# A change to a kernel

A Trainium2 kernel in Tile for eight cores. Each change is traced through the code before it is run; then its result is given, and at the end why.

## The inputs

From the reference program:

~~~python
kernel_name = 'mk_decoder_preln_d1_seqx_r4_9e4102'
~~~

The reference program's inputs, by name, type and shape, before any split over the cores:

~~~text
x: bfloat16 [4, 512, 512]
ctx_2048: bfloat16 [4, 512, 512]
L0_attn_W_qkv: bfloat16 [8192, 512]
L0_attn_W_z: bfloat16 [4096, 512]
L0_attn_W_b: bfloat16 [32, 512]
L0_attn_W_a: bfloat16 [32, 512]
L0_attn_conv_w: bfloat16 [8192, 1, 4]
L0_attn_dt_bias: bfloat16 [32]
L0_attn_A_log: bfloat16 [32]
L0_attn_norm_w: bfloat16 [128]
L0_attn_W_out: bfloat16 [512, 4096]
L0_ffn_w1: bfloat16 [2048, 512]
L0_ffn_w2: bfloat16 [512, 2048]
~~~

## The kernel

This version passes the check below. Parts that the changes do not touch are left out, as marked.

~~~python
import concourse.bass as bass
from concourse import mybir
F32 = mybir.dt.float32
BF = mybir.dt.bfloat16
F16 = mybir.dt.float16
I32 = mybir.dt.int32
ET = mybir.EngineType
AF = mybir.ActivationFunctionType
ALU = mybir.AluOpType
AX = mybir.AxisListType
PSUM = bass.MemoryType.PSUM
DRAM = bass.MemoryType.DRAM
# ... lines 13 to 32 left out
def bc(ap, axis, n):
    u = ap.unsqueeze(axis)
    sh = list(u.shape)
    sh[axis] = n
    return u.broadcast_to(sh)
def kernel(tc, ins, outs):
# ... lines 39 to 44 left out
    V, A, P, G, S = nc.vector, nc.scalar, nc.tensor, nc.gpsimd, nc.sync
    from contextlib import ExitStack
    with ExitStack() as st:
        cst = st.enter_context(tc.tile_pool(name="cst", bufs=1))
        fx = st.enter_context(tc.tile_pool(name="fx", bufs=1))
        ov = st.enter_context(tc.tile_pool(name="ov", bufs=1))
        ps_pool = st.enter_context(tc.tile_pool(name="ps", bufs=8, space=PSUM))
        dr = st.enter_context(tc.tile_pool(name="dr", bufs=1, space=DRAM))
        def ps(shape, dt=F32):
            return ps_pool.tile(shape, dt, tag="ps", name="ps")
# ... lines 55 to 79 left out
        vecs = cst.tile([1, 32], BF, name="vecs")
# ... lines 81 to 88 left out
        nwc = cst.tile([128, 1], BF, name="nwc")
# ... lines 90 to 98 left out
        WoT = fx.tile([128, 16, 512], BF, name="WoT")
        S.dma_start_transpose(out=WoT[:], in_=Wo[:, :])
        ident = cst.tile([128, 128], BF, name="ident")
        G.memset(ident[:], 0.0)
        G.affine_select(out=ident[:], in_=ident[:], compare_op=ALU.not_equal, fill=1.0, base=0,
                        pattern=[[-1, 128]], channel_multiplier=1)
        nhalf = cst.tile([128, 4], F32, name="nhalf")
        G.memset(nhalf[:], -0.5)
        istk = cst.tile([128, 64], BF, name="istk")
        G.memset(istk[:], 0.0)
        for j in range(2):
            G.affine_select(out=istk[:], in_=istk[:], compare_op=ALU.not_equal, fill=1.0, base=-64 * j,
                            pattern=[[-1, 64]], channel_multiplier=1)
        istk2 = cst.tile([128, 64], BF, name="istk2")
        G.tensor_scalar(istk2[:], istk[:], 2.0, None, op0=ALU.mult)
        u128 = cst.tile([128, 128], F32, name="u128")
# ... lines 115 to 140 stand in the diff
            G.affine_select(out=sel[:], in_=sel[:], compare_op=ALU.not_equal, fill=1.0, base=-32 * m,
                            pattern=[[-1, 16]], channel_multiplier=1)
        ones = cst.tile([128, 128], BF, name="ones")
        G.memset(ones[:], 1.0)
        small = st.enter_context(tc.tile_pool(name="small", bufs=4))
        def ln_stats(src_list, n):
            mv = small.tile([128, 4, 2], F32, name="mv")
            for i, s_ in enumerate(src_list):
# ... lines 149 to 152 left out
            V.tensor_scalar(ve[:, 0:n], mv[:, 0:n, 1], 1e-5, None, op0=ALU.add)
            rs = small.tile([128, 4], F32, name="rs")
            G.tensor_tensor(rs[:, 0:n], ve[:, 0:n], nhalf[:, 0:n], op=ALU.pow)
            return mv, rs
        def rsqrt_steps(dst, src, np_, n, pool, its):
            xh = pool.tile([128, n], F32, name="rqx", bufs=1)
            t = pool.tile([128, n], F32, name="rqt", bufs=1)
            V.tensor_scalar(dst.bitcast(I32), src.bitcast(I32), -0.5, 1597463007.0, op0=ALU.mult, op1=ALU.add)
            V.tensor_scalar(xh[0:np_, :], src, -0.5, None, op0=ALU.mult)
            for _ in range(its):
                V.tensor_tensor(t[0:np_, :], dst, dst, op=ALU.mult)
                V.tensor_tensor(t[0:np_, :], t[0:np_, :], xh[0:np_, :], op=ALU.mult)
                yield
                V.scalar_tensor_tensor(dst, t[0:np_, :], 1.5, dst, op0=ALU.add, op1=ALU.mult)
# ... lines 167 to 169 left out
        for i in range(4):
            xn = ov.tile([128, 512], BF, name="xn", tag="xn", bufs=2, offset=4096)
            V.tensor_scalar(xn[:], xt[:, i, :], mv[:, i, 0:1], rs[:, i:i + 1], op0=ALU.subtract, op1=ALU.mult)
            pt = ps([128, 4, 128], BF)
            for k in range(4):
                P.transpose(pt[:, k, :], xn[:, k * 128:(k + 1) * 128], ident[:])
            A.activation(hT[:, :, i * 128:(i + 1) * 128], pt[:], AF.Copy)
        pcw = ps([128, 4, 32], BF)
        for k in range(4):
            P.transpose(pcw[:, k, :], cwn[:, k::4], ident[0:32, 0:32])
        wcol = cst.tile([128, 4, 32], BF, name="wcol")
# ... lines 181 to 195 stand in the diff
                for k in range(4):
                    P.matmul(pab[:, tt, :], lhsT=hT[:, k, tt * 128:(tt + 1) * 128], rhs=wabT[:, k, :],
                             start=(k == 0), stop=(k == 3))
            pvec = ps([128, 32])
            P.matmul(pvec[:], lhsT=ones[0:1, :], rhs=vecs[:], start=True, stop=True)
            vbc = cst.tile([128, 32], F32, name="vbc")
            V.tensor_copy(vbc[:, 0:16], pvec[:, 0:16])
            A.activation(vbc[:, 16:32], pvec[:, 16:32], AF.Exp)
            gx = ov.tile([128, 4, 32], F32, name="gx", offset=93952)
            V.tensor_tensor(gx[:, :, 0:16], pab[:, :, 0:16], bc(vbc[:, 0:16], 1, 4), op=ALU.add)
# ... lines 206 to 208 left out
            A.activation(ga[:], ga[:], AF.Exp, scale=-1.0)
            A.activation(ga[:], ga[:], AF.Ln, bias=1.0)
            yield
            spl = ov.tile([128, 4, 32], F32, name="spl", offset=94976)
            V.scalar_tensor_tensor(spl[:], gx[:], 0.0, ga[:], op0=ALU.max, op1=ALU.add)
            V.scalar_tensor_tensor(g[:].rearrange("p (a h) -> p a h", a=4), spl[:, :, 0:16], -1.0,
                                   bc(vbc[:, 16:32], 1, 4), op0=ALU.mult, op1=ALU.mult)
            V.tensor_scalar(lnb[:].rearrange("p (a h) -> p a h", a=4), spl[:, :, 16:32], -1.0, None, op0=ALU.mult)
            yield
            yield
            pGT = ps([16, 512])
# ... lines 220 to 227 stand in the diff
            V.tensor_copy(ghl[0:16, :], gt32[:])
            gr1 = ov.tile([16, 512], F32, name="gr1", offset=80640)
            V.tensor_tensor(gr1[:], gt32[:], ghl[0:16, :], op=ALU.subtract)
            gm16 = ov.tile([16, 512], BF, name="gm16", offset=82688)
            V.tensor_copy(gm16[:], gr1[:])
            V.tensor_copy(ghl[32:48, :], gm16[:])
            V.tensor_tensor(ghl[64:80, :], gr1[:], gm16[:], op=ALU.subtract)
# ... lines 235 to 261 stand in the diff
        wdr = dr.tile([8, 128, 2048], BF, name="wdr")
        def quant(src, np_, n, sc, aoff, toff):
            sm = small.tile([128, 1], F32, name="qsm")
            V.tensor_reduce(sm[0:np_, :], src, axis=AX.X, op=ALU.add, apply_absolute_value=True)
            V.tensor_scalar(sc, sm[0:np_, :], 1.0 / n, 1e-5, op0=ALU.mult, op1=ALU.max)
            th = small.tile([128, 2], F32, name="qth")
            V.tensor_scalar(th[0:np_, 0:1], sc, 0.5, None, op0=ALU.mult)
            V.tensor_scalar(th[0:np_, 1:2], sc, -0.5, None, op0=ALU.mult)
            a = ov.tile([128, n], BF, name="qa%d" % aoff, offset=aoff)
            V.tensor_scalar(a[0:np_, :], src, th[0:np_, 1:2], None, op0=ALU.is_lt)
            t = ov.tile([128, n], BF, name="qt%d" % toff, offset=toff)
            V.scalar_tensor_tensor(t[0:np_, :], src, th[0:np_, 0:1], a[0:np_, :], op0=ALU.is_gt, op1=ALU.subtract)
            V.tensor_scalar(t[0:np_, :], t[0:np_, :], sc, None, op0=ALU.mult)
            return t
        def wquant():
            for a_ in range(2):
# ... lines 278 to 282 left out
                for k in range(4):
                    P.transpose(pt[:, k, :], t[:, k * 128:(k + 1) * 128], ident[:])
                A.activation(pay[:, 0:1024].rearrange("p (k c) -> p k c", k=4)[:, :, a_ * 128:(a_ + 1) * 128], pt[:], AF.Copy)
# ... lines 286 to 291 left out
            for kg in range(4):
                pt = ps([128, 4, 64], BF)
                for kk in range(4):
                    k = kg * 4 + kk
                    P.transpose(pt[:, kk, :], t2[0:64, k * 128:(k + 1) * 128], ident[0:64, 0:64])
                A.activation(pay[:, 1024 + kg * 256:1024 + (kg + 1) * 256].rearrange("p (k c) -> p k c", k=4), pt[:], AF.Copy)
                yield
            S.dma_start(out=pdr[:], in_=pay[:])
            V.tensor_scalar(WoT[:].rearrange("p a b -> p (a b)"), WoT[:].rearrange("p a b -> p (a b)"), nwc[:], None,
# ... lines 301 to 308 stand in the diff
            pp = ps([128, 512])
            for k in range(4):
                P.matmul(pp[:], lhsT=w[:, k, c * 128:(c + 1) * 128], rhs=hT[:, k, :], start=(k == 0), stop=(k == 3))
            pre = ov.tile([128, 516], BF, name="pre", tag="pre", bufs=4, offset=28160)
            G.memset(pre[:, 0:4], 0.0)
            A.activation(pre[:, 4:516], pp[:], AF.Copy)
            dg = ov.tile([128, 4, 128], BF, name="dg", tag="dg", bufs=4, offset=34816)
            (V if dve_dg else G).tensor_tensor(dg[:], bc(ident[:], 1, 4), bc(wcol[:, :, ct], 2, 128), op=ALU.mult)
            res.append((pre, dg))
            yield
        def conv_qk(pre, dg, j, isk, sqs):
# ... lines 320 to 334 stand in the diff
        def qk_stream(isk):
            res, sqs = [], []
            for n in range(8):
                i = (0 if isk else 2) + n // 4
                need(i)
                yield from pre_units(i, n % 4, n + (8 if isk else 0), res, True)
                if n % 4 == 3:
                    need(i + 4)
                if n >= 1:
                    yield from conv_qk(*res[n - 1], n - 1, isk, sqs)
                if n >= 2:
                    norm_qk(*sqs[n - 2])
            yield from conv_qk(*res[7], 7, isk, sqs)
            norm_qk(*sqs[6])
            yield
            yield
            norm_qk(*sqs[7])
        def v_stream():
            res = []
            def conv(h):
                pre, dg = res[h]
                pc = ps([128, 4, 128])
                for tt in range(4):
                    for k in range(4):
                        s0 = tt * 128 + k + 1
                        P.matmul(pc[:, tt, :], lhsT=pre[:, s0:s0 + 128], rhs=dg[:, k, :],
                                 start=(k == 0), stop=(k == 3))
                A.activation(vtok[:, :, h, :], pc[:], AF.Silu)
                yield
            for h in range(16):
                i = 4 + h // 4
                need(i)
                yield from pre_units(i, h % 4, 16 + h, res, False)
                if h % 4 == 3:
                    need(i + 4)
                if h >= 1:
                    yield from conv(h - 1)
            yield from conv(15)
        szh = [None]
        def z_stream():
            szh[0] = ov.tile([128, 16, 512], BF, name="sz", offset=98304)
            for h in range(16):
# ... lines 377 to 383 left out
                A.activation(szh[0][:, h, :], pp[:], AF.Silu)
                yield
        n2 = cst.tile([128, 32], F32, name="n2")
        n1 = cst.tile([128, 32], F32, name="n1")
        ka = cst.tile([128, 32], F32, name="ka")
        ks = cst.tile([128, 64], F32, name="ks")
        skn = cst.tile([128, 64], F32, name="skn")
        q2e = cst.tile([128, 32], F32, name="q2e")
        def knorms():
            k2c = cst.tile([128, 32], F32, name="k2c")
            V.tensor_scalar(k2c[:], kqp[0][:].rearrange("p a b -> p (a b)"), 1e-24, None, op0=ALU.max)
            for _ in rsqrt_steps(n1[:], k2c[:], 128, 32, cst, 3):
                pass
            V.tensor_tensor(n2[:], n1[:], n1[:], op=ALU.mult)
            V.tensor_tensor(ka[:], k2c[:], n1[:], op=ALU.mult)
# ... lines 399 to 491 stand in the diff
                                bc(ks[:, c0:c0 + 8].rearrange("p (j e) -> p j e", e=2), 3, 128), op=ALU.mult)
                yield
        def step(gen):
            try:
                next(gen)
# ... lines 497 to 508 stand in the diff
                b_ = step(kk_) or b_
# ... lines 510 to 515 stand in the diff
            def fill_c():
                yield from qk_stream(False)
# ... lines 518 to 551 stand in the diff
                a_ = step(fill)
                b_ = step(wq)
                c_ = step(sd)
                if not (a_ or b_ or c_):
                    break
        sz = szh[0]
        dump(nc, "Db", Db[:])
        with tc.collective(replica_groups=GRP, shared_outs=[wdr[:]], sems=1) as cc:
            inc = cc.remote_dma_broadcast_einops(wdr[:], pdr[:], remote_sem=cc.sems[0], repeat="R p f -> S R p f")
            cc.wait_inc(cc.sems[0], inc, acquire=[wdr[:]])
        wE = ov.tile([128, 8, 2048], BF, name="wE", offset=0)
        St = [ov.tile([128, 4, 128], BF, name="St%d" % i, offset=38912 + i * 1024) for i in range(4)]
        Sd = [ov.tile([128, 4, 128], BF, name="Sd%d" % i, offset=43008 + i * 1024) for i in range(4)]
        xnA = fx.tile([128, 512], BF, name="xnA")
        xnB = fx.tile([128, 512], BF, name="xnB")
        xns = [xnA, xnB]
        x2s = [ov.tile([128, 512], F32, name="x2_0", offset=73472), ov.tile([128, 512], F32, name="x2_1", offset=36864)]
        og = dr.tile([2, 8, 128, 512], BF, name="og")
# ... lines 570 to 621 stand in the diff
            own = slice(64 * p_, 64 * p_ + 64)
            oth = slice(64 - 64 * p_, 128 - 64 * p_)
# ... lines 624 to 630 stand in the diff
                A.activation(us[:, q * 4:q * 4 + 4, :], sz[:, q * 4:q * 4 + 4, tt * 128:tt * 128 + 128], AF.Square)
                yield
            prs = ps([128, 16])
            for h in range(16):
                P.matmul(prs[:, h:h + 1], lhsT=us[:, h, :], rhs=ones[:, 0:1], start=True, stop=True)
            rr = small.tile([128, 16], F32, name="rr", bufs=1)
            V.scalar_tensor_tensor(rr[:].rearrange("p (j e) -> p j e", e=2), prs[:].rearrange("p (j e) -> p j e", e=2),
                                   1.0 / 128, bc(q2e[:, tt * 8:tt * 8 + 8], 2, 2), op0=ALU.mult, op1=ALU.add)
            rp = small.tile([128, 16], F32, name="rp", bufs=1)
            yield from rsqrt_steps(rp[:], rr[:], 128, 16, small, 2)
            rt = small.tile([128, 16], BF, name="rt", bufs=1)
# ... lines 642 to 644 left out
            P.transpose(prt[:], rt[:], ident[:])
            rb = small.tile([16, 128], BF, name="rb", bufs=1)
            A.activation(rb[:], prt[:], AF.Copy)
            yield
            for q in range(4):
                pb = ps([128, 4, 128])
                for hi in range(4):
                    h = q * 4 + hi
                    P.matmul(pb[:, hi, :], lhsT=ident[0:16, h:h + 1].broadcast_to([16, 128]), rhs=rb[:],
                             start=True, stop=True)
                for jc in range(2):
                    c0 = tt * 128 + jc * 64
                    yv = kq[:, 2 * q:2 * q + 2, tt, :].rearrange("p j (e t) -> p j e t", e=2)
                    V.tensor_tensor(yv[:, :, :, bass.ds(voff[jc ^ p_], 64)],
                                    pb[:, :, jc * 64:jc * 64 + 64].rearrange("p (j e) t -> p j e t", e=2),
                                    sz[:, q * 4:q * 4 + 4, c0:c0 + 64].rearrange("p (j e) t -> p j e t", e=2), op=ALU.mult)
                yield
            pO = ps([128, 512])
            for h in range(16):
                P.matmul(pO[:], lhsT=kq[:, h // 2, tt, (h % 2) * 128:(h % 2) * 128 + 128], rhs=WoT[:, h, :],
# ... lines 665 to 668 left out
            A.activation(snd[own, :], pO[oth, :], AF.Copy)
            V.tensor_tensor(x1[own, :], pO[own, :], xo[own, :], op=ALU.add)
            yield
            ev = vtok[own, 0:2, :, :].rearrange("p a b c -> p (a b c)").rearrange("p (r f) -> p r f", r=8)
            dst = evd[p_][:] if i == 0 else ev
            with tc.collective(replica_groups=GRP, shared_outs=[dst], sems=1) as cc:
                inc = cc.remote_dma_broadcast_einops(dst, snd[own, :], remote_sem=cc.sems[0], repeat="R p f -> S R p f" if i == 0 else "R p f -> S p R f")
                cc.wait_inc(cc.sems[0], inc, acquire=[dst])
# ... lines 677 to 688 left out
        def ctx_load(tt):
            i, p_ = tt // 2, tt % 2
            own = slice(64 * p_, 64 * p_ + 64)
            row = 64 - 64 * p_
            if i == 0:
                cxs[p_] = fx.tile([128, 512], BF, name="cx%d" % p_)
                vTs[p_] = fx.tile([128, 4, 66], BF, name="vT%d" % p_)
            cx, vT = cxs[p_], vTs[p_]
            if i == 0:
                G.memset(cx[row:row + 64, :], 0.0)
                G.memset(cx[row:row + 1, :], 1.0)
            S.dma_start(out=cx[own, :], in_=ctx[0, bass.ds(shalf * 64 + 128 * tt, 64), :])
            yield
            yield
            pt = ps([128, 4, 64], BF)
            for k in range(4):
                P.transpose(pt[:, k, :], cx[own, k * 128:(k + 1) * 128], ident[own, own])
            if i == 0:
                G.memset(vT[:, :, 64:66], 1.0)
            V.tensor_copy(vT[:, :, 0:64], pt[:])
            yield
        def xattn(tt):
# ... lines 711 to 716 left out
            for _ in range(waits[tt]):
# ... lines 718 to 720 left out
            V.tensor_tensor(x1[own, :], x1[own, :], recv[tt], op=ALU.add)
# ... lines 722 to 726 left out
            V.tensor_scalar(ve[own, :], mv[own, 1:2], 1e-5, None, op0=ALU.add)
            rs = small.tile([128, 1], F32, name="xrs")
            G.tensor_tensor(rs[own, :], ve[own, :], nhalf[own, 0:1], op=ALU.pow)
            V.tensor_scalar(xn_[own, :], x1[own, :], mv[own, 0:1], rs[own, :], op0=ALU.subtract, op1=ALU.mult)
# ... lines 731 to 733 left out
            for m in range(4):
                pS = ps([128, 512])
                P.matmul(pS[:], lhsT=xn_[own, m * 128:(m + 1) * 128], rhs=cx[own, :], start=True, stop=True)
                V.reduce_max(mx[:, m:m + 1], pS[:], axis=AX.X)
# ... lines 738 to 741 left out
            pm = ps([128, 512], BF)
            for m in range(4):
                P.transpose(pm[row:row + 1, m * 128:(m + 1) * 128], mxb[:, m:m + 1], ident[:])
            A.activation(xn_[row:row + 1, :], pm[row:row + 1, :], AF.Copy)
            yield
            yield
            eT = ov.tile([128, 4, 512], BF, name="eT", tag="eT", bufs=2, offset=47872)
            for n in range(4):
                pS = ps([128, 512])
                P.matmul(pS[:], lhsT=cx[:, n * 128:(n + 1) * 128], rhs=xn_[:], start=True, stop=True)
                A.activation(eT[:, n, :], pS[:], AF.Exp, scale=0.125)
                yield
            pr = ps([128, 4, 128])
            for m in range(4):
                for n in range(4):
                    P.matmul(pr[:, m, 0:65], lhsT=eT[:, n, m * 128:(m + 1) * 128], rhs=vT[:, n, 0:65],
# ... lines 758 to 764 stand in the diff
            px = ps([128, 512])
            for m in range(4):
                P.matmul(px[own, m * 128:(m + 1) * 128], lhsT=rT[:, m, :], rhs=ident[:], start=True, stop=True)
            V.tensor_tensor(x2s[i][own, :], x1[own, :], px[own, :], op=ALU.add)
            yield
        def ffn(i):
# ... lines 771 to 773 left out
            V.tensor_scalar(xn3[:], x2[:], mv[:, 0, 0:1], rs[:, 0:1], op0=ALU.subtract, op1=ALU.mult)
# ... lines 775 to 785 left out
            V.tensor_scalar(xq[:], xn3[:], sc[:, 1:2], 1536.0, op0=ALU.mult, op1=ALU.add)
            xi = ov.tile([128, 512], BF, name="xi", offset=59136)
            V.tensor_scalar(xi[:], xq[:], -1536.0, 127.0, op0=ALU.add, op1=ALU.min)
            for _ in range(4):
                yield
            pt = ps([128, 4, 128], BF)
            for k in range(4):
                P.transpose(pt[:, k, :], xi[:, k * 128:(k + 1) * 128], ident[:])
            xiT = ov.tile([128, 4, 128], BF, name="xiT", offset=60160)
            A.activation(xiT[:], pt[:], AF.Copy)
# ... lines 796 to 799 left out
            for n in range(4):
# ... lines 801 to 804 left out
                A.activation(gl[:, n * 512:(n + 1) * 512], ph[:],
                             AF.Gelu_apprx_tanh, scale=sc[:, 2:3])
# ... lines 807 to 814 left out
            for n in range(4):
                gq = ov.tile([128, 512], F16, name="gq", tag="gq", bufs=2, offset=65280)
                V.tensor_scalar(gq[:], gl[:, n * 512:(n + 1) * 512], s2[:, 1:2], 1536.0, op0=ALU.mult, op1=ALU.add)
                gi = ov.tile([128, 512], BF, name="gi", tag="gi", bufs=2, offset=67328)
                V.tensor_scalar(gi[:], gq[:], -1536.0, 127.0, op0=ALU.add, op1=ALU.min)
                yield
                pt = ps([128, 4, 128], BF)
                for k in range(4):
                    P.transpose(pt[:, k, :], gi[:, k * 128:(k + 1) * 128], ident[:])
                A.activation(giT[:, n * 4:n * 4 + 4, :], pt[:], AF.Copy)
# ... lines 825 to 832 left out
            V.scalar_tensor_tensor(ob[:], pf[:], s2[:, 2:3], x2[:], op0=ALU.mult, op1=ALU.add)
            yield
            with tc.collective(replica_groups=GRP, shared_outs=[og[i]], sems=1) as cc:
                inc = cc.remote_dma_broadcast_einops(og[i], ob[:], remote_sem=cc.sems[0], repeat="R p f -> S R p f")
                cc.wait_inc(cc.sems[0], inc, acquire=[og[i]])
            for p_ in range(2):
                o = out[:, :, :].rearrange("b (t h p) f -> t b h p f", h=2, p=64)[2 * i + p_]
                S.dma_start(out=o, in_=og[i, :, 64 * p_:64 * p_ + 64, :].rearrange("(b h) p f -> b h p f", h=2))
            yield
        queue = []
# ... lines 843 to 851 stand in the diff
                    if not step(g_):
# ... lines 853 to 890 stand in the diff
            while queue:
                f(1)
            queue.append(seq(wait_units(4), xattn(3)))
            queue.append(ffn(0))
            while queue:
                f(1)
            for _ in ffn(1):
                pass
~~~

## The check

Each version is built for the chip and then run in the instruction-level simulator with its race detector on. The run must end, and the outputs must be finite and agree with the reference within bounds. A version can fail by a data race, a semaphore race, a deadlock, NaN or inf, wrong values, a read of memory that it has not written, or a refusal by the build. The simulator fills memory that was never written with NaN and refuses most reads of bytes that still belong to an earlier tile. Tile gives a tile its slot at its first write; tiles of one tag take their slots in the order in which the code first writes them, while other ready work may be reordered; a deadlock over slots is found when the kernel is built.

## Change 1, to the kernel above

~~~diff
--- before.py
+++ after.py
@@ -115,26 +115,16 @@
         G.memset(u128[:], 1.0)
         G.affine_select(out=u128[:], in_=u128[:], compare_op=ALU.is_ge, fill=0.0, base=0,
                         pattern=[[1, 128]], channel_multiplier=-1)
-        G.memset(u128[0:64, 64:128], 0.0)
-        us128 = cst.tile([128, 128], F32, name="us128")
-        G.tensor_copy(us128[:, 0:64], u128[:, 64:128])
-        G.tensor_copy(us128[:, 64:128], u128[:, 0:64])
-        hj = cst.tile([128, 2, 128], F32, name="hj")
-        G.memset(hj[:], 0.0)
-        G.memset(hj[0:64, 0, :], 1.0)
-        G.memset(hj[64:128, 1, :], 1.0)
-        ch128 = cst.tile([128, 128], F32, name="ch128")
-        G.memset(ch128[:], 0.0)
-        G.memset(ch128[0:64, 0:64], 1.0)
-        G.memset(ch128[64:128, 64:128], 1.0)
-        mask = cst.tile([128, 2, 64], BF, name="mask")
-        G.memset(mask[:], 1.0)
-        for j in range(2):
-            sl = mask[64 * j:64 * j + 64]
-            G.affine_select(out=sl[:, 0, :], in_=sl[:, 0, :], compare_op=ALU.is_gt, fill=0.0, base=0,
-                            pattern=[[1, 64]], channel_multiplier=-1)
-            G.affine_select(out=sl[:, 1, :], in_=sl[:, 1, :], compare_op=ALU.is_ge, fill=0.0, base=0,
-                            pattern=[[1, 64]], channel_multiplier=-1)
+        onesf = cst.tile([128, 128], F32, name="onesf")
+        G.memset(onesf[:], 1.0)
+        strict = cst.tile([128, 128], BF, name="strict")
+        G.memset(strict[:], 1.0)
+        G.affine_select(out=strict[:], in_=strict[:], compare_op=ALU.is_gt, fill=0.0, base=0,
+                        pattern=[[1, 128]], channel_multiplier=-1)
+        low = cst.tile([128, 128], BF, name="low")
+        G.memset(low[:], 0.0)
+        G.affine_select(out=low[:], in_=low[:], compare_op=ALU.is_ge, fill=-30000.0, base=0,
+                        pattern=[[1, 128]], channel_multiplier=-1)
         sel = cst.tile([80, 16], BF, name="sel")
         G.memset(sel[:], 0.0)
         for m in range(3):
@@ -181,15 +171,16 @@
         V.tensor_copy(wcol[:], pcw[:])
         g = cst.tile([128, 64], F32, name="g")
         lnb = cst.tile([128, 64], F32, name="lnb")
-        Gc = cst.tile([128, 5, 64], F32, name="Gc")
+        Gc = cst.tile([128, 2, 64], F32, name="Gc")
         ghl = cst.tile([80, 512], BF, name="ghl")
         G.memset(ghl[:], 0.0)
-        eg = cst.tile([128, 2, 64], F32, name="eg")
-        egc = cst.tile([128, 2, 64], F32, name="egc")
+        eg = cst.tile([128, 64], F32, name="eg")
+        egc = cst.tile([128, 64], F32, name="egc")
+        gsl = cst.tile([128, 64], F32, name="gsl")
         ksl = cst.tile([128, 64], F32, name="ksl")
         kse = cst.tile([128, 64], F32, name="kse")
-        Db = ov.tile([128, 4, 16, 64], BF, name="Db", offset=47872)
-        dtm = ov.tile([128, 8, 8, 64], F32, name="dtm", offset=98304)
+        Db = fx.tile([128, 4, 16, 128], BF, name="Db")
+        dtm = ov.tile([128, 2, 4, 4, 128], F32, name="dtm", offset=98304)
         def gates():
             pab = ps([128, 4, 32])
             for tt in range(4):
@@ -220,8 +211,8 @@
             for tt in range(4):
                 P.matmul(pGT[:, tt * 128:(tt + 1) * 128], lhsT=g[:, tt * 16:(tt + 1) * 16], rhs=u128[:],
                          start=True, stop=True)
-            pG = ps([128, 5, 64])
-            for i, m in enumerate([u128[:], us128[:], ch128[:], hj[:, 0, :], hj[:, 1, :]]):
+            pG = ps([128, 2, 64])
+            for i, m in enumerate([u128[:], onesf[:]]):
                 P.matmul(pG[:, i, :], lhsT=m, rhs=g[:], start=True, stop=True)
             gt32 = ov.tile([16, 512], F32, name="gt32", offset=78592)
             V.tensor_copy(gt32[:], pGT[:])
@@ -235,27 +226,27 @@
             V.tensor_copy(Gc[:], pG[:])
             yield
             yield
-            for tt in range(4):
-                for hh in range(2):
-                    pd = ps([128, 8, 64])
-                    for hi in range(8):
-                        h = hh * 8 + hi
-                        for j in range(2):
-                            c0 = tt * 128 + j * 64
-                            P.matmul(pd[j * 64:j * 64 + 64, hi, :], lhsT=sel[:, h:h + 1].broadcast_to([80, 64]),
-                                     rhs=ghl[:, c0:c0 + 64], start=True, stop=True)
-                    d_ = dtm[:, tt * 2 + hh, :, :]
-                    c0 = tt * 16 + hh * 8
-                    V.tensor_tensor(d_, pd[:], bc(Gc[:, 0, c0:c0 + 8], 2, 64), op=ALU.subtract)
-                    V.scalar_tensor_tensor(d_, d_, 0.0, bc(lnb[:, c0:c0 + 8], 2, 64), op0=ALU.min, op1=ALU.add)
-                    yield
-            V.tensor_tensor(ksl[:], Gc[:, 2, :], Gc[:, 0, :], op=ALU.subtract)
-            V.tensor_tensor(ksl[:], ksl[:], lnb[:], op=ALU.add)
+            V.tensor_tensor(gsl[:], Gc[:, 0, :], lnb[:], op=ALU.subtract)
+            V.tensor_tensor(ksl[:], Gc[:, 1, :], gsl[:], op=ALU.subtract)
+        def decay(tt):
+            for q in range(4):
+                pd = ps([128, 4, 128])
+                P.matmul(pd[:], lhsT=ident[:], rhs=bc(low[:], 1, 4), start=True, stop=False)
+                for hi in range(4):
+                    h = q * 4 + hi
+                    P.matmul(pd[:, hi, :], lhsT=sel[:, h:h + 1].broadcast_to([80, 128]),
+                             rhs=ghl[:, tt * 128:tt * 128 + 128], start=False, stop=(hi == 3))
+                c0 = tt * 16 + q * 4
+                V.tensor_tensor(dtm[:, tt % 2, q, :, :], pd[:], bc(gsl[:, c0:c0 + 4], 2, 128), op=ALU.subtract)
+                yield
+        def decay_exps(pr_):
+            for t_ in (2 * pr_, 2 * pr_ + 1):
+                for hf in range(2):
+                    A.activation(Db[:, t_, hf * 8:hf * 8 + 8, :].rearrange("p (a h) t -> p a h t", a=2),
+                                 dtm[:, t_ % 2, 2 * hf:2 * hf + 2, :, :], AF.Exp)
         def gate_exps():
-            for tt in range(4):
-                A.activation(Db[:, tt, :, :].rearrange("p (a h) t -> p a h t", a=2), dtm[:, 2 * tt:2 * tt + 2, :, :], AF.Exp)
-            A.activation(eg[:], Gc[:, 0:2, :], AF.Exp)
-            A.activation(egc[:], Gc[:, 3:5, :], AF.Exp)
+            A.activation(eg[:], Gc[:, 0, :], AF.Exp)
+            A.activation(egc[:], Gc[:, 1, :], AF.Exp)
             A.activation(kse[:], ksl[:], AF.Exp)
         pay = ov.tile([128, 2048], BF, name="pay", offset=38912)
         pdr = dr.tile([128, 2048], BF, name="pdr")
@@ -301,8 +292,10 @@
                             op0=ALU.mult)
         kq = fx.tile([128, 8, 4, 256], BF, name="kq")
         vtok = fx.tile([128, 4, 16, 128], BF, name="vtok")
-        def ksl_(j, tt, a, b):
-            return kq[:, j, tt, a * 64:b * 64]
+        def kk(j, tt):
+            return kq[:, j, tt, 0:128]
+        def qq(j, tt):
+            return kq[:, j, tt, 128:256]
         kqp = [None, None]
         def pre_units(i, c, ct, res, dve_dg):
             w = pieces[i]
@@ -320,15 +313,14 @@
             pc = ps([128, 512])
             for k in range(4):
                 P.matmul(pc[:], lhsT=dg[:, k, :], rhs=pre[:, k + 1:k + 513], start=(k == 0), stop=(k == 3))
-            kv = kq[:, j, :, :].rearrange("p t (s c) -> p t s c", s=4)
-            dst = kv[:, :, 0:4:3, :] if isk else kv[:, :, 1:3, :]
-            A.activation(dst, pc[:].rearrange("p (a b c) -> p a b c", a=4, b=2), AF.Silu)
-            sq = ov.tile([128, 4, 2, 64], BF, name="sq", tag="sq", bufs=2, offset=32768)
+            dst = kq[:, j, :, 0:128] if isk else kq[:, j, :, 128:256]
+            A.activation(dst, pc[:].rearrange("p (a b) -> p a b", a=4), AF.Silu)
+            sq = ov.tile([128, 4, 128], BF, name="sq", tag="sq", bufs=2, offset=32768)
             G.tensor_tensor(sq[:], dst, dst, op=ALU.mult)
             sqs.append((sq, j, isk))
             yield
         def norm_qk(sq, j, isk):
-            sqf = sq[:].rearrange("p a b c -> p (a b c)")
+            sqf = sq[:].rearrange("p a b -> p (a b)")
             for tt in range(4):
                 P.matmul(kqp[0 if isk else 1][:, tt, j:j + 1], lhsT=sqf[:, tt * 128:(tt + 1) * 128], rhs=ones[:, 0:1],
                          start=True, stop=True)
@@ -399,93 +391,98 @@
         def kscales():
             def v3(t):
                 return t.rearrange("p (b e) -> p b e", e=2)
-            V.scalar_tensor_tensor(v3(skn[:]), v3(eg[:, 0, :]), -1.0, bc(n1[:], 2, 2), op0=ALU.mult, op1=ALU.mult)
+            V.scalar_tensor_tensor(v3(skn[:]), v3(eg[:]), -1.0, bc(n1[:], 2, 2), op0=ALU.mult, op1=ALU.mult)
             V.tensor_tensor(v3(ks[:]), v3(kse[:]), bc(n2[:], 2, 2), op=ALU.mult)
-        PI = [fx.tile([128, 16, 2, 64], BF, name="PI%d" % i) for i in range(4)]
-        That = [fx.tile([128, 16, 64], BF, name="That%d" % i) for i in range(4)]
-        def pi_diag(tt):
-            for jc in range(2):
-                b = slice(64 - 64 * jc, 128 - 64 * jc)
-                G.tensor_tensor(PI[tt][b, :, jc, :], bc(istk[b, :], 1, 16),
-                                bc(eg[b, 1, tt * 16:tt * 16 + 16], 2, 64), op=ALU.mult)
+        That = [fx.tile([128, 16, 128], BF, name="That%d" % i) for i in range(4)]
+        PB = [slice(0, 64), slice(64, 128)]
+        def zero_that():
+            for t_ in range(4):
+                G.memset(That[t_][64:128, :, 0:64], 0.0)
         def kqpart(tt):
-            KM = ov.tile([128, 8, 64], BF, name="KM", tag="KM", bufs=4, offset=74496)
-            pk = ps([128, 8, 64])
-            for j in range(8):
-                P.matmul(pk[0:64, j, :], lhsT=ksl_(j, tt, 0, 1), rhs=ksl_(j, tt, 1, 2), start=True, stop=True)
-                P.matmul(pk[64:128, j, :], lhsT=ksl_(j, tt, 3, 4), rhs=ksl_(j, tt, 2, 3), start=True, stop=True)
-            for j in range(8):
-                V.scalar_tensor_tensor(KM[:, j, :], pk[:, j, :], n2[:, tt * 8 + j:tt * 8 + j + 1], mask[:, 1, :],
-                                       op0=ALU.mult, op1=ALU.mult)
-            for half in range(2):
-                a = slice(64 * half, 64 * half + 64)
-                V.tensor_tensor(PI[tt][a, :, half, :].rearrange("p (j e) t -> p j e t", e=2),
-                                bc(KM[a, :, :], 2, 2),
-                                Db[a, tt, :, :].rearrange("p (j e) t -> p j e t", e=2), op=ALU.mult)
-            pi_diag(tt)
-            yield
+            for jg in range(2):
+                KQ = ov.tile([128, 4, 128], BF, name="KM", tag="KM", bufs=4, offset=74496)
+                pk = ps([128, 4, 128])
+                for jj in range(4):
+                    j = jg * 4 + jj
+                    P.matmul(pk[:, jj, :], lhsT=kk(j, tt), rhs=qq(j, tt), start=True, stop=True)
+                c0 = tt * 8 + jg * 4
+                V.tensor_tensor(KQ[:], pk[:], bc(n2[:, c0:c0 + 4], 2, 128), op=ALU.mult)
+                d_ = Db[:, tt, jg * 8:jg * 8 + 8, :].rearrange("p (j e) t -> p j e t", e=2)
+                V.tensor_tensor(d_, bc(KQ[:], 2, 2), d_, op=ALU.mult)
+                yield
         def newton(tt, hh):
             h0 = hh * 8
-            KM = ov.tile([128, 4, 64], BF, name="KM", tag="KM", bufs=4, offset=74496)
-            pk = ps([128, 4, 64])
+            KM = ov.tile([128, 4, 128], BF, name="KM", tag="KM", bufs=4, offset=74496)
+            pk = ps([128, 4, 128])
             for jj in range(4):
                 j = hh * 4 + jj
-                P.matmul(pk[0:64, jj, :], lhsT=ksl_(j, tt, 0, 1), rhs=ksl_(j, tt, 0, 1), start=True, stop=True)
-                P.matmul(pk[64:128, jj, :], lhsT=ksl_(j, tt, 3, 4), rhs=ksl_(j, tt, 3, 4), start=True, stop=True)
+                P.matmul(pk[:, jj, :], lhsT=kk(j, tt), rhs=kk(j, tt), start=True, stop=True)
             for jj in range(4):
                 j = hh * 4 + jj
                 V.scalar_tensor_tensor(KM[:, jj, :], pk[:, jj, :], n2[:, tt * 8 + j:tt * 8 + j + 1],
-                                       mask[:, 0, :], op0=ALU.mult, op1=ALU.mult)
-            Ao = ov.tile([128, 8, 64], BF, name="Ao", tag="Ao", bufs=4, offset=56064)
-            V.tensor_tensor(Ao[:].rearrange("p (j e) t -> p j e t", e=2), bc(KM[:], 2, 2),
-                            Db[:, tt, h0:h0 + 8, :].rearrange("p (j e) t -> p j e t", e=2), op=ALU.mult)
-            R = ov.tile([128, 8, 64], BF, name="R", tag="R", bufs=6, offset=60160)
+                                       strict[:], op0=ALU.mult, op1=ALU.mult)
+            Ao = ov.tile([128, 8, 64], BF, name="Ao", tag="Ao", bufs=3, offset=56064)
+            U12 = ov.tile([128, 8, 64], BF, name="U12", tag="U12", bufs=6, offset=47872)
+            for dst, rows, c0 in ((Ao, PB[0], 0), (Ao, PB[1], 64), (U12, PB[0], 64)):
+                V.tensor_tensor(dst[rows, :, :].rearrange("p (j e) t -> p j e t", e=2), bc(KM[rows, :, c0:c0 + 64], 2, 2),
+                                Db[rows, tt, h0:h0 + 8, c0:c0 + 64].rearrange("p (j e) t -> p j e t", e=2), op=ALU.mult)
+            R = ov.tile([128, 8, 64], BF, name="R", tag="R", bufs=6, offset=59136)
             V.tensor_tensor(R[:], bc(istk[:], 1, 8), Ao[:], op=ALU.subtract)
             yield
             pt = ps([128, 8, 64])
             for hi in range(8):
-                for j in range(2):
-                    a = slice(64 * j, 64 * j + 64)
+                for a in PB:
                     P.matmul(pt[a, hi, :], lhsT=Ao[a, hi, :], rhs=istk[a, :], start=True, stop=True)
-            At = ov.tile([128, 8, 64], BF, name="At", tag="At", bufs=4, offset=66304)
+            At = ov.tile([128, 8, 64], BF, name="At", tag="At", bufs=5, offset=65280)
             V.tensor_tensor(At[:], pt[:], bc(istk[:], 1, 8), op=ALU.add)
             yield
             for it in range(5):
                 py = ps([128, 8, 64])
                 for hi in range(8):
-                    for j in range(2):
-                        a = slice(64 * j, 64 * j + 64)
+                    for a in PB:
                         P.matmul(py[a, hi, :], lhsT=R[a, hi, :], rhs=At[a, hi, :], start=True, stop=True)
                 Z = ov.tile([128, 8, 64], BF, name="Z", tag="Z", bufs=4, offset=70400)
                 V.tensor_tensor(Z[:], bc(istk2[:], 1, 8), py[:], op=ALU.subtract)
                 yield
                 pr = ps([128, 8, 64])
                 for hi in range(8):
-                    for j in range(2):
-                        a = slice(64 * j, 64 * j + 64)
+                    for a in PB:
                         P.matmul(pr[a, hi, :], lhsT=Z[a, hi, :], rhs=R[a, hi, :], start=True, stop=True)
-                if it < 4:
-                    R = ov.tile([128, 8, 64], BF, name="R", tag="R", bufs=6, offset=60160)
-                    A.activation(R[:], pr[:], AF.Copy)
-                else:
-                    c0 = tt * 8 + hh * 4
-                    V.tensor_tensor(That[tt][:, h0:h0 + 8, :].rearrange("p (j e) t -> p j e t", e=2),
-                                    pr[:].rearrange("p (j e) t -> p j e t", e=2),
-                                    bc(bc(ka[:, c0:c0 + 4], 2, 2), 3, 64), op=ALU.mult)
-                yield
-        Kst, ThE = [None] * 4, [None] * 4
+                if it == 4:
+                    pT = ps([128, 8, 64])
+                    for hi in range(8):
+                        P.matmul(pT[0:64, hi, :], lhsT=R[0:64, hi, :], rhs=Z[0:64, hi, :], start=True, stop=True)
+                    RT = ov.tile([128, 8, 64], BF, name="RT", tag="RT", bufs=2, offset=54016)
+                    A.activation(RT[0:64, :, :], pT[0:64, :, :], AF.Copy)
+                R = ov.tile([128, 8, 64], BF, name="R", tag="R", bufs=6, offset=59136)
+                A.activation(R[:], pr[:], AF.Copy)
+                yield
+            ka_ = bc(ka[:, tt * 8 + hh * 4:tt * 8 + hh * 4 + 4], 2, 2)
+            for rows, c0 in ((PB[0], 0), (PB[1], 64)):
+                G.tensor_tensor(That[tt][rows, h0:h0 + 8, c0:c0 + 64].rearrange("p (j e) t -> p j e t", e=2),
+                                R[rows, :, :].rearrange("p (j e) t -> p j e t", e=2),
+                                bc(ka_[rows, :, :], 3, 64), op=ALU.mult)
+            pm = ps([128, 8, 64])
+            for hi in range(8):
+                P.matmul(pm[64:128, hi, :], lhsT=U12[0:64, hi, :], rhs=RT[0:64, hi, :], start=True, stop=True)
+            M1 = U12
+            A.activation(M1[64:128, :, :], pm[64:128, :, :], AF.Copy, scale=-1.0)
+            yield
+            px = ps([128, 8, 64])
+            for hi in range(8):
+                P.matmul(px[0:64, hi, :], lhsT=M1[64:128, hi, :], rhs=R[64:128, hi, :], start=True, stop=True)
+            V.tensor_tensor(That[tt][0:64, h0:h0 + 8, 64:128].rearrange("p (j e) t -> p j e t", e=2),
+                            px[0:64, :, :].rearrange("p (j e) t -> p j e t", e=2),
+                            bc(ka_[0:64, :, :], 3, 64), op=ALU.mult)
+            yield
+        Kst = [None] * 4
         def prep(tt):
-            th = ov.tile([128, 16, 64], BF, name="ThE", tag="ThE", bufs=2, offset=86784)
-            ThE[tt] = th
-            G.tensor_tensor(th[:], That[tt][:], bc(skn[:, tt * 16:tt * 16 + 16], 2, 64), op=ALU.mult)
             Ks = ov.tile([128, 16, 128], BF, name="Ks", tag="Ks", bufs=2, offset=78592)
             Kst[tt] = Ks
             for jg in range(2):
                 pk = ps([128, 4, 128])
                 for jj in range(4):
-                    j = jg * 4 + jj
-                    P.matmul(pk[0:64, jj, :], lhsT=ksl_(j, tt, 0, 1), rhs=ident[:], start=True, stop=True)
-                    P.matmul(pk[64:128, jj, :], lhsT=ksl_(j, tt, 3, 4), rhs=ident[:], start=True, stop=True)
+                    P.matmul(pk[:, jj, :], lhsT=kk(jg * 4 + jj, tt), rhs=ident[:], start=True, stop=True)
                 c0 = tt * 16 + jg * 8
                 V.tensor_tensor(Ks[:, jg * 8:jg * 8 + 8, :].rearrange("p (j e) c -> p j e c", e=2),
                                 bc(pk[:], 2, 2),
@@ -497,12 +494,16 @@
                 return True
             except StopIteration:
                 return False
+        def seq(*gs):
+            for g_ in gs:
+                yield from g_
         with tc.manual_schedule(engines={ET.PE, ET.Activation, ET.DVE, ET.Pool}):
             kqp[0] = ps([128, 4, 8])
-            ga_, kk_ = gates(), qk_stream(True)
+            ga_, kk_ = seq(gates(), decay(0), decay(1)), qk_stream(True)
             step(ga_)
             step(kk_)
             step(kk_)
+            zero_that()
             while True:
                 a_ = step(ga_)
                 b_ = step(kk_)
@@ -510,6 +511,7 @@
                 if not (a_ or b_):
                     break
             gate_exps()
+            decay_exps(0)
             knorms()
             kscales()
             kqp[1] = ps([128, 4, 8])
@@ -518,34 +520,41 @@
                 V.tensor_scalar(q2e[:], kqp[1][:].rearrange("p a b -> p (a b)"), 1e-24, 1e-6, op0=ALU.max, op1=ALU.mult)
                 yield from v_stream()
                 yield from z_stream()
+            def side():
+                yield from decay(2)
+                yield from decay(3)
+                decay_exps(1)
+                yield
+                for t_ in (0, 1, 2):
+                    while newt_done[t_] < 2:
+                        yield
+                    yield from kqpart(t_)
+                    if t_ < 2:
+                        yield from prep(t_)
+                while newt_done[3] < 2:
+                    yield
+                yield from kqpart(3)
             fill = fill_c()
             wq = wquant()
-            def side():
-                yield from kqpart(0)
-                yield from prep(0)
-                for t_ in (1, 2):
-                    yield from kqpart(t_)
-                yield from prep(1)
-                yield from kqpart(3)
-            for _ in range(9):
+            for _ in range(8):
                 step(fill)
-            starts = [3 * e for e in range(8)]
             chains = []
             sd = side()
-            rnd = 0
-            while starts or chains:
-                if starts and starts[0] <= rnd:
-                    e = 8 - len(starts)
-                    starts.pop(0)
-                    chains.append(newton(e // 2, e % 2))
+            newt_done = [0] * 4
+            rnd, nxt = 0, 0
+            while nxt < 8 or chains:
+                if nxt < 8 and rnd >= 2.7 * nxt:
+                    chains.append((nxt // 2, newton(nxt // 2, nxt % 2)))
+                    nxt += 1
                 for ch in list(chains):
-                    if not step(ch):
+                    if not step(ch[1]):
                         chains.remove(ch)
+                        newt_done[ch[0]] += 1
                 for _ in range(2):
                     step(fill)
-                if rnd % 3 == 2:
+                if rnd % 2 == 0:
                     step(wq)
-                if rnd > 16 and rnd % 3 == 0:
+                else:
                     step(sd)
                 rnd += 1
             while True:
@@ -570,52 +579,53 @@
         evd = [dr.tile([8, 64, 512], BF, name="evd%d" % i) for i in range(2)]
         x1s, cxs, vTs = [None] * 2, [None] * 2, [None] * 2
         def e_units(c, q, Es):
-            tt, jc = c // 2, c % 2
-            oh = slice(64 - 64 * jc, 128 - 64 * jc)
             E = ov.tile([128, 4, 128], BF, name="E", tag="E", bufs=6, offset=90880)
-            Es.append(E)
+            Eq = None
             if c > 0:
+                c0 = c * 16 + q * 4
                 pk = ps([128, 4, 128])
                 for jj in range(2):
-                    j = q * 2 + jj
-                    P.matmul(pk[:, 2 * jj:2 * jj + 2, :], lhsT=ksl_(j, tt, 2 * jc, 2 * jc + 2),
+                    P.matmul(pk[:, 2 * jj:2 * jj + 2, :], lhsT=kk(q * 2 + jj, c),
                              rhs=St[q][:, 2 * jj:2 * jj + 2, :], start=True, stop=True)
-                A.activation(E[:], pk[:], AF.Copy)
-            else:
-                G.memset(E[oh, :, :], 0.0)
+                V.tensor_tensor(E[:], pk[:], bc(skn[:, c0:c0 + 4], 2, 128), op=ALU.mult)
+                Eq = ov.tile([128, 4, 128], BF, name="Eq", tag="Eq", bufs=4, offset=86784)
+                pk = ps([128, 4, 128])
+                for jj in range(2):
+                    P.matmul(pk[:, 2 * jj:2 * jj + 2, :], lhsT=qq(q * 2 + jj, c),
+                             rhs=St[q][:, 2 * jj:2 * jj + 2, :], start=True, stop=True)
+                for hi in range(4):
+                    A.activation(Eq[:, hi, :], pk[:, hi, :], AF.Copy, scale=eg[:, c0 + hi:c0 + hi + 1])
+            Es.append((E, Eq))
         def d_units(c, q, Es):
-            tt, jc = c // 2, c % 2
-            hs = slice(64 * jc, 64 * jc + 64)
+            E = Es[q][0]
             pq = ps([128, 4, 128])
             for hi in range(4):
                 h = q * 4 + hi
-                P.matmul(pq[hs, hi, :], lhsT=That[tt][hs, h, :], rhs=vtok[hs, tt, h, :], start=True, stop=(c == 0))
+                P.matmul(pq[:, hi, :], lhsT=That[c][:, h, :], rhs=vtok[:, c, h, :], start=True, stop=(c == 0))
                 if c > 0:
-                    P.matmul(pq[hs, hi, :], lhsT=ThE[tt][hs, h, :], rhs=Es[q][hs, hi, :], start=False, stop=True)
-            A.activation(Es[q][hs, :, :], pq[hs, :, :], AF.Copy)
+                    P.matmul(pq[:, hi, :], lhsT=That[c][:, h, :], rhs=E[:, hi, :], start=False, stop=True)
+            A.activation(E[:], pq[:], AF.Copy)
         def u_units(c, q, Es):
-            if c == 7:
+            if c == 3:
                 return
-            tt, jc = c // 2, c % 2
-            hs = slice(64 * jc, 64 * jc + 64)
             pS = ps([128, 4, 128])
             for hi in range(4):
-                P.matmul(pS[:, hi, :], lhsT=Kst[tt][hs, q * 4 + hi, :], rhs=Es[q][hs, hi, :], start=True, stop=True)
+                P.matmul(pS[:, hi, :], lhsT=Kst[c][:, q * 4 + hi, :], rhs=Es[q][0][:, hi, :], start=True, stop=True)
             if c > 0:
                 V.tensor_tensor(St[q][:], Sd[q][:], pS[:], op=ALU.add)
             else:
                 V.tensor_copy(St[q][:], pS[:])
-            if c < 6:
-                c1 = c + 1
-                col = (c1 // 2) * 16 + q * 4
-                G.tensor_tensor(Sd[q][:], St[q][:], bc(egc[:, c1 % 2, col:col + 4], 2, 128), op=ALU.mult)
-        def o_units(c, hh, Es):
-            tt, jc = c // 2, c % 2
-            po = ps([128, 8, 64])
-            for hi in range(8):
-                h = hh * 8 + hi
-                P.matmul(po[:, hi, :], lhsT=Es[h // 4][:, h % 4, :], rhs=PI[tt][:, h, jc, :], start=True, stop=True)
-            d = sz[:, hh * 8:hh * 8 + 8, c * 64:c * 64 + 64]
+            if c < 2:
+                col = (c + 1) * 16 + q * 4
+                G.tensor_tensor(Sd[q][:], St[q][:], bc(egc[:, col:col + 4], 2, 128), op=ALU.mult)
+        def o_units(c, q, Es):
+            po = ps([128, 4, 128])
+            for hi in range(4):
+                h = q * 4 + hi
+                P.matmul(po[:, hi, :], lhsT=Es[q][0][:, hi, :], rhs=Db[:, c, h, :], start=True, stop=(c == 0))
+                if c > 0:
+                    P.matmul(po[:, hi, :], lhsT=Es[q][1][:, hi, :], rhs=ident[:], start=False, stop=True)
+            d = sz[:, q * 4:q * 4 + 4, c * 128:c * 128 + 128]
             V.tensor_tensor(d, po[:], d, op=ALU.mult)
         def finish_tt(tt):
             i, p_ = tt // 2, tt % 2
@@ -624,7 +634,7 @@
             if p_ == 0:
                 x1s[i] = ov.tile([128, 512], F32, name="x1", tag="x1", bufs=2, offset=69376)
             x1 = x1s[i]
-            xo = fx.tile([128, 512], BF, name="xo", tag="xo", bufs=1)
+            xo = ov.tile([128, 512], BF, name="xo", offset=77568)
             S.dma_start(out=xo[own, :], in_=x[0, bass.ds(shalf * 64 + 128 * tt, 64), :])
             us = vtok[:, tt, :, :]
             for q in range(4):
@@ -758,7 +768,7 @@
                              start=(n == 0), stop=(n == 3))
             rc = small.tile([128, 4], F32, name="rc")
             V.reciprocal(rc[:], pr[:, :, 64])
-            rT = fx.tile([128, 4, 64], BF, name="rT", tag="rT", bufs=2)
+            rT = ov.tile([128, 4, 64], BF, name="rT", offset=47104)
             V.tensor_tensor(rT[:], pr[:, :, 0:64], bc(rc[:], 2, 64), op=ALU.mult)
             yield
             yield
@@ -843,9 +853,6 @@
         def wait_units(n):
             for _ in range(n):
                 yield
-        def seq(*gs):
-            for g_ in gs:
-                yield from g_
         def f(n=2):
             for _ in range(n):
                 for g_ in list(queue):
@@ -853,38 +860,43 @@
                         queue.remove(g_)
         def emit_chunk(c):
             Es = []
-            for q in range(4):
-                e_units(c, q, Es)
-            f()
+            e_units(c, 0, Es)
+            e_units(c, 1, Es)
+            f(1)
+            e_units(c, 2, Es)
             d_units(c, 0, Es)
+            f(1)
+            e_units(c, 3, Es)
             d_units(c, 1, Es)
             u_units(c, 0, Es)
-            f()
+            f(1)
             d_units(c, 2, Es)
+            u_units(c, 1, Es)
+            o_units(c, 0, Es)
+            f(1)
             d_units(c, 3, Es)
-            u_units(c, 1, Es)
-            f()
             u_units(c, 2, Es)
+            o_units(c, 1, Es)
+            f(2)
             u_units(c, 3, Es)
-            o_units(c, 0, Es)
-            o_units(c, 1, Es)
-            f()
+            o_units(c, 2, Es)
+            f(2)
+            o_units(c, 3, Es)
+            f(2)
         with tc.manual_schedule(engines={ET.PE, ET.Activation, ET.DVE, ET.Pool}):
             tail_const()
             S.dma_start(out=wE[:], in_=wdr[:].rearrange("s p f -> p s f"))
-            for c in range(8):
+            for c in range(4):
                 if c == 1:
-                    queue.append(seq(ctx_load(0), ctx_load(1)))
+                    queue.append(finish_tt(0))
+                    queue.append(seq(ctx_load(0), ctx_load(1), prep(2)))
                 if c == 2:
-                    queue.append(prep(2))
-                    queue.append(finish_tt(0))
-                    queue.append(seq(xattn(0), ctx_load(2)))
-                if c == 4:
                     queue.append(prep(3))
                     queue.append(finish_tt(1))
+                    queue.append(seq(xattn(0), ctx_load(2)))
+                if c == 3:
+                    queue.insert(0, finish_tt(2))
                     queue.append(seq(xattn(1), ctx_load(3)))
-                if c == 6:
-                    queue.insert(0, finish_tt(2))
                 emit_chunk(c)
             queue.insert(0, finish_tt(3))
             queue.append(xattn(2))
~~~

### Trace

1. The diff, hunk by hunk.
 - Constants: `us128`, `hj`, `ch128` and `mask` go. `onesf`, `strict` and `low` (each 128x128) arrive.
 - Gates: `Gc` shrinks to 2 planes, `eg`/`egc` become flat, `gsl` is new. `Db` moves to `fx` with 128 columns, and `dtm` becomes `[128, 2, 4, 4, 128]`.
 - `decay(tt)` is split out of `gates`, and `decay_exps(pr_)` out of `gate_exps`.
 - `kq` is split by `kk`/`qq`, `sq` is reshaped, and `PI` is removed.
 - `That` becomes 128x128 per head. `kqpart` works in place on `Db`. `newton` gains `U12`, `RT` and a block combine.
 - Schedule: `side` and the round loop are rewritten, and `newt_done` is new.
 - Chunks: four instead of eight, with `Eq` and a two-part `o_units`. `xo` and `rT` move into `ov`, and `emit_chunk` is rewritten.

2. Constants. `low` is memset to 0, then `is_ge` keeps 0 where column minus partition is at least 0 and fills -30000 elsewhere. `ident` as stationary operand copies it into `pd`. Both operands are bf16 and are written before use, so this closes.

3. `decay` in PSUM. `pd` is 4*128*4 = 2048 bytes, one bank. The first matmul covers all 512 columns with `start=True, stop=False`, and the four that follow use `start=False`. Does any later one clear bits? The Trainium skill says a matmul without `first_mm` adds where the bit is set, and all 512 columns were set by the first. Nothing clears them, so the sums are right.

4. `dtm` against `sz`. Both sit at offset 98304 with 16384 bytes. Can `sz` be first written while `dtm` is still needed?
 - `qk_stream(False)` yields 1 + 7*2 + 1 + 2 = 18 times.
 - `v_stream` yields 1 + 15*2 + 1 = 32 times.
 - `z_stream` therefore begins at fill step 51. Eight steps come first and two follow per round, so step 51 falls in round 21.
 - The last `dtm` reader is `decay_exps(1)`, stepped from `side`.
 - `side` moves only on odd rounds: four steps for `decay(2)`, four for `decay(3)`, and the ninth runs `decay_exps(1)`.
 - Odd rounds 1, 3, ..., 17 give nine steps, so it is issued in round 17.
 Round 17 precedes round 21, so the overlap is harmless.

5. Slots of `dtm`. `decay(2)` writes `tt % 2 = 0`, already read by `decay_exps(0)`, which is issued before the loop. Tile tracks that write-after-read. Closed.

6. First reads of `Db`, now that its planes are filled in two lots. Who writes `Db[:, 2]`? `decay_exps(0)` writes `t_` = 0 and 1 only. `decay_exps(1)` writes 2 and 3, in round 17 by step 4. The only other writer is `kqpart`, which runs later still and also reads `Db` first.

7. Who reads `Db[:, 2]` first? Chains start by `if nxt < 8 and rnd >= 2.7 * nxt`, at most one per round:
 - nxt 0: round 0
 - nxt 1: 2.7, round 3
 - nxt 2: 5.4, round 6
 - nxt 3: 8.1, round 9
 - nxt 4: 10.8, round 11
 - nxt 5: 13.5, round 14
 - nxt 6: 16.2, round 17
 - nxt 7: 18.9, round 19
 `nxt = 4` is `newton(2, 0)`. In the round in which it is appended, the loop over `chains` steps it at once. Before its first `yield` it issues `V.tensor_tensor(dst[rows...], bc(KM...), Db[rows, tt, h0:h0 + 8, c0:c0 + 64]...)` with `tt = 2`.

8. Does anything hold that chain until the exps are issued? `newt_done` gates only `side`; no test in `newton` or in the start condition looks at `decay_exps(1)`. By the end of round 10, `side` has had rounds 1, 3, 5, 7, 9: four steps of `decay(2)` and one of `decay(3)`. The eight opening steps touch only `fill`. In round 11 `Db[:, 2, 0:8, :]` has therefore no writer earlier in the program. `newton(2, 1)` in round 14 reads `Db[:, 2, 8:16]` in the same state. In round 17 the chains are stepped before `side`, so `newton(3, 0)` also reads plane 3 a few instructions before its exps.

9. Could scheduling put the exps first? The block runs under `manual_schedule` for PE, Activation, DVE and Pool. Dependencies follow the traced order, in which the read comes before the write; the later write becomes a write-after-read and waits for the read. `Db` is a fresh `fx` tile, and `decay_exps(0)` filled only planes 0 and 1. The bytes read are unwritten ones, which the simulator holds as NaN.

10. `newton` combine. The `U12` product needs K on partitions 0 to 63 and lands in `pm[64:128]`. `M1` lies on partitions 64 to 127, as does `R[64:128]`. `RT` is written at `it == 4` before it is used. Operands share their row ranges, so this closes.

11. Offsets in `ov`. `U12` 47872 to 54016, `RT` to 56064, `Ao` to 59136, `R` to 65280, `At` to 70400, `Z` to 74496, `KM` to 78592, `Ks` to 86784, `Eq` to 90880, `E` to 97024. They abut without overlap. `rT` (512 bytes at 47104) fits between `Sd`, ending at 47104, and 47872.

12. Space. `Db` adds 16384 bytes to `fx`, the removed `PI` returns 16384, and `That` grows from 8192 to 16384. `xo` and `rT` leave `fx`, and the constants shrink. The total cannot be formed with lines left out; growth is a few KiB.

13. Chunk loop. In `d_units` each head's start/stop pair finishes before the next head's start, so clearing the bank's bits costs nothing. `o_units` at `c == 0` skips `Eq`, which is None there. `prep(2)` is queued at chunk 1 and `prep(3)` at chunk 2. `u_units` returns at `c == 3`, so `Kst[3]` is never read.

14. Forecast. The fault of steps 7 to 9 is certain, because the order is fixed by counts in the loop. The first `newton(2, 0)` instruction on `Db[:, 2]` should be met as a read of memory that nothing has written. It might be reported instead as NaN flowing out of that read, but the unwritten read comes first. Nothing else examined fails earlier.

Verdict before the run: it reads memory that it has not written, or goes out of bounds (chance of passing: 4 in 100).

### Result

The version read memory that it had not written, or went out of bounds.

~~~text
concourse.bass_interp.WorkerFailure: Worker process crashed during simulation: 1 (exit code 1), 2 (exit code 1), 3 (exit code 1), 4 (exit code 1), 5 (exit code 1), 6 (exit code 1), 7 (exit code 1), 8 (exit code 1)
Worker 1 raised RuntimeError: Attempt to read data for sbuf tensor Db_256 (id: 50) accessed memory that's uninitialized
(The other workers' errors are in this exception's `raised`, and on stderr.)
~~~

## Trying a fix

Steps 7 to 9 found it: the message's `Db_256`, uninitialized on worker 1, is `Db`, whose plane 2 `newton(2, 0)` reads in round 11, while `decay_exps(1)` comes in round 17. A repair must issue `side`'s ninth step before round 11; stepping `side` every early round does so.

~~~diff
--- before.py
+++ after.py
@@ -555,5 +555,5 @@
                 if rnd % 2 == 0:
                     step(wq)
-                else:
+                if rnd < 9 or rnd % 2 == 1:
                     step(sd)
                 rnd += 1
~~~

Rounds 0 to 8 now give `side` nine steps, so `decay_exps(1)` fills planes 2 and 3 in round 8, ahead of the chains of rounds 11, 14, 17 and 19. `kqpart(0)` may start in round 17, when `newt_done[0]` is 2 and the q stream is finished. Each `pd` is consumed within its step, and no tile is added, so slots should hold. Wrong values or a fault in the chunk loop, hidden until now, are the main risk. Chance of passing: 77 in 100.

The patched version passed the check.

The run confirms that both halves of `Db` are filled before their readers; the patched version was not run on a chip. The patch cures the fault. It gives up the alternation with `wq` in rounds 0 to 8 only in part: `step(wq)` keeps its even rounds, and `sd` is stepped in the even ones too. "A repair must issue `side`'s ninth step before round 11" is too strong: a test in `nxt < 8 and rnd >= 2.7 * nxt` could hold the chains instead. The order still rests on counts.

## Why change 1 failed

In the kernel before, `gate_exps()` filled all of `Db` before any chain began, so the chains needed no test. Change 1 split the filling, and the traced order decides: a read traced before the write of its bytes cannot be supplied by that write.

A chip would be harmed: by the code's order the chains would use whatever those SBUF bytes held, and the decays arrive too late. That is not run.

The trace in hindsight. The forecast was right, and steps 7 and 8 decided it. The count of 4 + 4 yields plus one step, the sums of step 4 (18 + 32 yields, `sz` from fill step 51 in round 21) and the offsets of step 11 also hold. The result settles the doubt in step 14 between NaN and an unwritten read: the simulator stopped at the read of `Db`. Step 12 rests partly on left-out lines for its total. The trace named no second fault, and the patched version passed without one showing.

To carry over. When a table filled once up front is split into portions filled by a generator stepped inside a loop, count the round in which each portion is issued and compare it with the round in which its first reader is stepped, if no test ties the two.
